# A change to a kernel

A Trainium2 kernel in raw Bass. Each change is traced through the code before it is run; then its result is given, and at the end why.

## The inputs

From the reference program:

~~~python
kernel_name = 'mk_vit_tower_d2_tok_img768_r4_fd49d6'
~~~

The reference program's inputs, by name, type and shape:

~~~text
x: float32 [8, 3, 64, 64]
L0_tok_W0: float32 [64, 48]
L0_tok_b0: float32 [64]
L0_tok_W1: float32 [64, 192]
L0_tok_b1: float32 [64]
L0_tok_W2: float32 [64, 768]
L0_tok_b2: float32 [64]
L0_tok_Wf: float32 [192, 192]
L0_tok_bf: float32 [192]
L0_tok_idx0: int32 [4096]
L0_tok_idx1: int32 [1024]
L0_tok_idx2: int32 [256]
L0_attn_w_in: float32 [576, 192]
L0_attn_w_out: float32 [192, 192]
L0_ffn_router_w: float32 [8, 192]
L0_ffn_w1: float32 [8, 192, 768]
L0_ffn_w2: float32 [8, 768, 192]
L1_attn_W_attn: float32 [192, 576]
L1_attn_b_attn: float32 [576]
L1_attn_P_q: float32 [192, 96]
L1_attn_P_k: float32 [192, 96]
L1_attn_P_v: float32 [192, 96]
L1_attn_W_back: float32 [96, 192]
L1_attn_W_proj: float32 [192, 192]
L1_attn_b_proj: float32 [192]
L1_ffn_Wr: float32 [8, 192]
L1_ffn_W1: float32 [8, 768, 192]
L1_ffn_b1: float32 [8, 768]
L1_ffn_W2: float32 [8, 192, 768]
L1_ffn_b2: float32 [8, 192]
L1_ffn_sW1: float32 [768, 192]
L1_ffn_sb1: float32 [768]
L1_ffn_sW2: float32 [192, 768]
L1_ffn_sb2: float32 [192]
~~~

## The kernel

This version passes the check below. Parts that the changes do not touch are left out, as marked.

~~~python
import concourse.bass as bass
import numpy as np
from concourse import mybir
from contextlib import ExitStack
F32 = mybir.dt.float32
BF16 = mybir.dt.bfloat16
F16 = mybir.dt.float16
I32 = mybir.dt.int32
U32 = mybir.dt.uint32
U8 = mybir.dt.uint8
ALU = mybir.AluOpType
ACT = mybir.ActivationFunctionType
AX = mybir.AxisListType
B, CH, IMG = 8, 3, 64
S, D = 256, 192
T = B * S
P = 128
# ... lines 18 to 20 left out
EMB = 64
H = 12
# ... lines 23 to 25 left out
E, FF = 8, 768
# ... lines 27 to 31 left out
PADDED = 3
AHEAD = 8
class Chain:
    def __init__(self, eng, sem, turn=None, each=0):
        self.eng, self.sem, self.n, self.turn, self.each = eng, sem, 0, turn, each
    def link(self, ins):
        self.n += 1
        ins.then_inc(self.sem, 1)
        self.eng.wait_ge(self.sem, self.n if self.turn is None else self.turn * self.each + self.n)
    def end(self):
        assert self.n == self.each
class Core:
    def __init__(self, nc, ctx):
        self.nc, self.ctx, self.sems, self.kept, self.done = nc, ctx, [], [], []
        self.h = self.sb("h", [P, NT, D], F32)
        self.ident = self.sb("ident", [P, P], F32)
        self.ident16 = self.sb("ident16", [P, P], F16)
        self.identb = self.sb("identb", [P, P], BF16)
        self.stats = self.sb("stats", [P, NT, 6], F32)
        self.scale = self.sb("scale", [P, 6], F32)
# ... lines 52 to 54 left out
    def sb(self, name, shape, dt=F32, ctx=None, side="left"):
        return (ctx or self.ctx).enter_context(self.nc.sbuf_tensor(name, shape, dt, side=side))
    def ps(self, name, shape, dt=F32, ctx=None):
        return (ctx or self.ctx).enter_context(self.nc.psum_tensor(name, shape, dt))
    def sem(self, name):
        self.sems.append(self.nc.alloc_semaphore(name))
        return self.sems[-1]
    def lasting(self, name):
        self.kept.append(self.nc.alloc_semaphore(name))
# ... lines 64 to 71 left out
    def reuse_semaphores(self, last=False):
# ... lines 73 to 77 left out
MATRICES = ("m0_w1", "m0_w2", "m1_w1", "m1_w2", "sh_w1", "sh_w2")
class Weigher:
    def __init__(self, c, a, tag, first, last, ctx, buffers=3, stage=None, places=None, pieces=None, early=0, shared=0):
        self.c, self.a, self.first, self.last = c, a, first, last
# ... lines 82 to 92 left out
        rows, width = src.shape
        return self.places[self.place[n]][0:rows, 0:width], src, self.c.peaks[0:rows, m, e:e + 1]
    def load(self, sp, first=0, last=None):
# ... lines 96 to 104 left out
        src, _, out = self.piece(n)
# ... lines 106 to 108 left out
        src, _, out = self.piece(n)
        self.wait_staged(dve, n)
        self.c.nc.vector.tensor_reduce(out, src, AX.X, ALU.max, apply_absolute_value=True)\
# ... lines 112 to 114 left out
        rows, width = self.a[MATRICES[m]].shape[1:]
# ... lines 116 to 124 left out
        src, _, out = self.in_turn(i, q)
        dve.wait_ge(self.staged[q], i * 16 + 16)
        self.c.nc.vector.tensor_reduce(out, src, AX.X, ALU.max, apply_absolute_value=True)\
# ... lines 128 to 140 left out
        scale, unscale = self.c.scale[:, m], self.c.unscale[:, m]
# ... lines 142 to 148 left out
    COUNT = 2 * E
# ... lines 150 to 163 left out
        self.high, self.low, self.framed, self.differed, self.lowered = (
            c.lasting(f"m0_{n}") for n in ("high", "low", "framed", "differed", "lowered"))
# ... lines 166 to 177 left out
        before = [m for m in range(n) if self.PLACE[m] == self.PLACE[n]]
# ... lines 179 to 189 left out
        src, hi, lo, scale = self.piece(n)
        act.wait_ge(self.staged[self.PLACE[n]], 16 * self.PLACE[0:n + 1].count(self.PLACE[n]))
        act.activation(hi, src, ACT.Identity, scale=scale).then_inc(self.high, 1)
    def difference(self, pe, n, banks):
        src, hi, lo, scale = self.piece(n)
# ... lines 195 to 205 left out
        src, hi, lo, scale = self.piece(n)
# ... lines 207 to 210 left out
        src, hi, lo, scale = self.piece(n)
# ... lines 212 to 221 left out
        self.top = c.sb("a0_top", [P, 8], F32, ctx)
# ... lines 223 to 246 left out
def embed(c, a, scratch, out, proj, xnT, vf, views, scale_of, weigher):
    nc = c.nc
    XS = 4096.0
    EACH = 6
    xn, xs, qk, raw, pad, magic, early, rest = views
    st, sc, top, peak, col, wi = c.stats, proj.sc, proj.top, proj.peak, proj.col, proj.wi
# ... lines 253 to 259 left out
        r0 = rest[:, T + pixels:T + pixels + 2 * B * EMB].rearrange("p (a b f) -> p a b f", a=2, b=B)
        views_of, at = [], 0
        for parts, outer, inner in ((P, 8, B * 12), (P, 2, B * 48), (P, B, 8 * 12), (P, B, 2 * 48), (DC, 2, B * 64),
                                    (DC, B, P)):
# ... lines 264 to 292 left out
        turned, kept, summed, shifted, planted, mixed, zkept, hkept, fused, measured = (
            c.sem(n) for n in ("tok_turned", "tok_kept", "tok_summed", "tok_shifted", "tok_planted", "tok_mixed",
                               "tok_zkept", "tok_hkept", "tok_fused", "tok_measured"))
        folded, wkept, sown, bkept, zset, crossed, widened, raised = (
            c.sem(f"tok_{n}") for n in ("folded", "wkept", "sown", "bkept", "zset", "crossed", "widened", "raised"))
        lower, upper = c.sem("tok_lower"), c.sem("tok_upper")
        chain = c.sem("tok_chain")
# ... lines 300 to 307 left out
        tiles = c.h[:].rearrange("p (b a) d -> p a b d", a=2)
# ... lines 309 to 752 left out
def attention0(c, a, scratch, out, proj, pieces, held):
    nc = c.nc
    RMAX, RABS = bass.bass_isa.ReduceOp.max, bass.bass_isa.ReduceOp.absmax
    sc, top, peak, room, wout, col = proj.sc, proj.top, proj.peak, proj.room, proj.wout, proj.col
    with ExitStack() as s:
# ... lines 758 to 771 left out
        with ExitStack() as s1:
# ... lines 773 to 780 left out
            qk = spare[0:DC, ends[2]:ends[3]].rearrange("p (m t) -> p m t", m=4)
            qki = spare[0:DC, ends[3]:ends[4]].bitcast(BF16).rearrange("p (m t) -> p m t", m=4)
            raw = spare[:, ends[4]:ends[5]].rearrange("p (a g u) -> p a g u", a=2, g=6)
# ... lines 784 to 800 left out
            NR, COUNT, LAST = 6, B * H * 2, 8
# ... lines 802 to 806 left out
            lg, rc, parts, rows, sel = (once[:, places[n]:places[n + 1]] for n in range(5))
            lg = lg.rearrange("p (b h t) -> p b h t", b=B, h=H)
            parts = parts.bitcast(BF16).rearrange("p (b w t) -> p b w t", b=B, t=2)
            rows = rows.bitcast(BF16).rearrange("r (b q) -> r b q", b=B)
            sel = sel.bitcast(BF16).rearrange("r (h q) -> r h q", h=HALFS)
            with ExitStack() as s2:
# ... lines 813 to 815 left out
                fold = c.sb("a0_fold", [P, 2, 8, P], F16, s2)
                pp = c.ps("a0_pp", [P, 2, 4, 2 * S], F32, s2)
                def score(pe, n, k, padded=None):
                    g, img = n % 3, k % B
                    if img < PADDED:
                        if img and padded:
                            pe.wait_ge(padded, 2 * img)
                        for qt in range(2):
                            for j in range(4):
                                r0, t0 = 32 * j, img * S
# ... lines 826 to 839 left out
                scored, read, chain, peaked, reduced, xrounded, lifted, padded, rounded, stored = (
                    c.sem(f"a0m_{n}") for n in ("scored", "read", "chain", "peaked", "reduced", "xrounded", "lifted",
                                                "padded", "rounded", "stored"))
                scored_again = c.sem("a0s_scored")
                with nc.Block(no_gpsimd_drain=True) as block:
# ... lines 845 to 873 left out
                    def _(act):
                        def pad_image(img):
                            t0 = img * S
# ... lines 877 to 884 left out
                        def round_image(img):
                            t0 = img * S
# ... lines 887 to 1043 left out
            with ExitStack() as s2:
# ... lines 1045 to 1049 left out
                copied = c.sem("a0c_copied")
# ... lines 1051 to 1061 left out
                with nc.Block(no_gpsimd_drain=True) as block:
# ... lines 1063 to 1068 left out
                    def _(pe):
                        def shift(i, n):
# ... lines 1071 to 1073 left out
                            for k in range(2):
                                r0 = k * (P // 2)
# ... lines 1076 to 1133 left out
                    def _(dve):
# ... lines 1135 to 1143 left out
                        def fetch(i, par):
                            v.tensor_copy(vnow[:, par], vi[:, bass.ds(i * 4 + 2 * par, 2), :]).then_inc(copied, 1)
# ... lines 1146 to 1176 left out
            with ExitStack() as s2:
# ... lines 1178 to 1192 left out
                pb = c.ps("a0_pb", [P, 2, 1024], BF16, s2)
# ... lines 1194 to 1396 left out
def experts(c, a, scratch, layer, total_d, prepared=None, following=None, back=None, pieces=None):
    nc = c.nc
    L = f"m{layer}"
    HEAD, TAIL, ROW = P, D - P, 2 * D
# ... lines 1401 to 1403 left out
    XS, GATE = 4096.0, float(2 ** 14)
    PRODUCTS = ((0, 0), (0, 1), (1, 0))
    SHARE_HIGH, SHARE_LOW = 3276.0, 0.2 * GATE - 3276.0
    NV, PARTS = 4, 3
    xn_d = scratch["xn"]
    W = 2 * FF
    with ExitStack() as s:
# ... lines 1411 to 1426 left out
        with ExitStack() as s1:
            stage = None if layer else c.sb(f"{L}_stage", [P, W], F32, s1)
            early = c.sb(f"{L}_early", [P, 2, NT * D], F32, s1)
            xn = early[:, 0].rearrange("p (t d) -> p t d", t=NT)
# ... lines 1431 to 1448 left out
            both = c.sb(f"{L}_both", [P, NT + 1, E], BF16, s1)
            ex = c.sb(f"{L}_ex", [P, NT, E], F32, s1)
            den = c.sb(f"{L}_den", [P, NT], F32, s1)
            halves = c.sb(f"{L}_halves", [P, E], F32, s1)
# ... lines 1453 to 1517 left out
            with nc.Block(no_gpsimd_drain=True) as block:
# ... lines 1519 to 1636 left out
                def _(act):
                    act.wait_ge(spread, 1)
                    act.activation(sd[:], rs[:], ACT.Sqrt).then_inc(rooted, 1)
                    def highs(*ns):
# ... lines 1641 to 1711 left out
                def _(dve):
# ... lines 1713 to 1789 left out
                    def mark(z, at, by):
                        shape = [P, NT, COLS]
                        rows = slice(z * NT, (z + 1) * NT)
# ... lines 1793 to 1913 left out
        with ExitStack() as s1:
# ... lines 1915 to 1922 left out
            lowered, downed, stored = ((c.sem(f"{L}f_{n}0"), c.sem(f"{L}f_{n}1"))
# ... lines 1924 to 1935 left out
            with nc.Block(no_gpsimd_drain=True) as block:
# ... lines 1937 to 2111 left out
                def _(dve):
                    v = nc.vector
                    def rows(i, u):
# ... lines 2115 to 2120 left out
                    def hidden(i, u):
                        w = 2 * P if large(i, u) else P
                        for n in range(3):
                            third = slice(n * 2 * w, (n + 1) * 2 * w)
# ... lines 2125 to 2156 left out
class Shared:
    XS = 4096.0
# ... lines 2159 to 2161 left out
    FIRST = ((0, 4), (0, 5), (0, 6), (0, 7), (0, 8), (0, 9), (1, 0), (0, 10), (0, 11), (0, 12), (1, 1), (1, 2),
# ... lines 2163 to 2166 left out
    def __init__(self, c, a, early, pu, xT, b2, ones, ctx):
# ... lines 2168 to 2179 left out
        self.py = c.ps("sh_py", [P, 2, 512], F32, ctx)
        self.loaded = [c.sem(f"sh_loaded{i}") for i in range(4)]
        (self.whigh, self.wlow, self.united, self.split, self.placed, self.upped, self.acted, self.hhigh, self.hlow,
         self.downed, self.added) = (
            c.sem(f"sh_{n}") for n in ("whigh", "wlow", "united", "split", "placed", "upped", "acted", "hhigh", "hlow",
# ... lines 2185 to 2194 left out
    def place_biases(self, sp):
        sp.wait_ge(self.split, 8)
# ... lines 2197 to 2200 left out
    def prepare(self, pool, router):
        c, g = self.c, self.nc.gpsimd
        units = Chain(pool, self.united).link
# ... lines 2204 to 2214 left out
        parts = Chain(pool, self.split).link
        bias, mine, own, scale = self.bb[:, 0:D], self.bb[:, D:D + 1], self.bb[:, D + 1:D + 2], self.bb[:, D + 2:]
# ... lines 2217 to 2224 left out
        src, dst, scale = self.matrices[i]
# ... lines 2226 to 2228 left out
        src, dst, scale = self.matrices[i]
# ... lines 2230 to 2271 left out
    def high(self, act, m):
        n, q = m // FC, m % FC
        act.wait_ge(self.acted, m + 1)
        if n == 1 and q == 0:
            act.wait_ge(self.wlow, 2)
        if n >= 3 and q == 0:
            act.wait_ge(self.downed, 4 * (n - 2))
        act.activation(self.hT[n % 3][:, 0, q, :], self.pu[:, m % 4, :], ACT.Identity, scale=self.hidden_scale)\
           .then_inc(self.hhigh, 1)
    def low(self, dve, m):
        n, q = m // FC, m % FC
        dve.wait_ge(self.hhigh, m + 1)
        self.nc.vector.scalar_tensor_tensor(self.hT[n % 3][:, 1, q, :], self.pu[:, m % 4, :], self.hidden_scale,
                                            self.hT[n % 3][:, 0, q, :], ALU.mult, ALU.subtract).then_inc(self.hlow, 1)
# ... lines 2286 to 2290 left out
class Halves:
    WIDTH = (2 * FF, FC * D)
    COUNT, FRONT, RAW, PARTS = 2 * E, 7, 4, 3
    def __init__(self, c, a, scratch, ctx):
        self.c, self.a, self.scratch = c, a, scratch
        self.raw = c.sb("hv_raw", [P, self.RAW, 2 * FF], F32, ctx)
        self.parts = c.sb("hv_parts", [P, self.PARTS, 2, 2 * FF], F16, ctx)
        self.fetched = [c.sem(f"hv_fetched{i}") for i in range(self.RAW)]
        self.put = [c.sem(f"hv_put{i}") for i in range(self.PARTS)]
        self.highs, self.scaled, self.lowered = (c.sem(f"hv_{n}") for n in ("highs", "scaled", "lowered"))
    def tiles(self, n):
        w = self.WIDTH[n % 2]
        return (self.raw[:, n % self.RAW, 0:w], self.parts[:, n % self.PARTS, :, 0:w],
                self.c.scale[:, 2 + n % 2:3 + n % 2])
    def fetch(self, sp, n):
        if n >= self.COUNT:
            return
        if n >= self.RAW:
            sp.wait_ge(self.lowered, n - self.RAW + 1)
        sp.dma_start(self.tiles(n)[0], self.a["m1_w2" if n % 2 else "m1_w1"][n // 2])\
          .then_inc(self.fetched[n % self.RAW], 16)
    def high(self, act, n):
        raw, parts, scale = self.tiles(n)
        act.wait_ge(self.fetched[n % self.RAW], 16 * (n // self.RAW + 1))
        if n >= self.PARTS:
            self.wait_put(act, n - self.PARTS)
        act.activation(parts[:, 0, :], raw, ACT.Identity, scale=scale).then_inc(self.highs, 1)
    def scale(self, act, n):
        raw, parts, scale = self.tiles(n)
        act.wait_ge(self.highs, n + 1)
        act.activation(raw, raw, ACT.Identity, scale=scale).then_inc(self.scaled, 1)
    def low(self, pool, n):
# ... lines 2323 to 2328 stand in the diff
                     self.tiles(n)[1]).then_inc(self.put[n % self.PARTS], 16)
    def wait_put(self, eng, n):
        eng.wait_ge(self.put[n % self.PARTS], 16 * (n // self.PARTS + 1))
class Folded:
    PARTS = 3
    KS = PARTS * HD1
    def __init__(self, c, a, ctx):
        self.c, self.a = c, a
        self.wa = c.sb("a1_wa", [DC, 2, 3, D + 1], F32, ctx)
        self.pm = c.sb("a1_pm", [DC, 2, 3, DK], F32, ctx)
        self.wb = c.sb("a1_wb", [DC, 2, DK], F32, ctx)
# ... lines 2340 to 2346 stand in the diff
        self.top = c.sb("a1_top", [P, 3], F32, ctx)
        wsc = c.sb("a1_wsc", [P, 4], F32, ctx)
        self.wscale, self.wunscale, self.vscale, self.sscale = (wsc[:, i:i + 1] for i in range(4))
    COUNT = 16 * 7
    def signals(self):
        (self.loaded, self.cleared, self.folded, self.wpeaked, self.wreduced, self.wscaled, self.wfolded, self.whigh,
         self.wlow, self.copied, self.chain) = (
            self.c.sem(f"a1f_{n}") for n in ("loaded", "cleared", "folded", "peaked", "reduced", "scaled", "back",
                                             "high", "low", "copied", "chain"))
    def load(self, sp):
        a = self.a
        for dst, name in ((self.wa, "wa"), (self.pm, "pm"), (self.wb, "wb"), (self.wp, "wp"), (self.rowc, "rowc"),
                          (self.mask, "mask")):
            sp.dma_start(dst[:], a[name]).then_inc(self.loaded, 16)
        sp.dma_start(self.wo[DK:DK + 1, :], a["bproj"]).then_inc(self.loaded, 16)
    def copies(self, part, m):
        rows = DC + m
        src = self.wc1[0:rows, part, m, 0:2 * DK].rearrange("p (h d) -> p h d", h=2 * H)
        return src.unsqueeze(2).to_broadcast([rows, 2 * H, self.PARTS, HD1])
    def triple(self, part, m):
        return self.wch[0:DC + m, part, m, :, :, 0:self.KS].rearrange("p r h (c d) -> p (r h) c d", c=self.PARTS)
    def clear(self, pool):
        pool.memset(self.wch, 0.0).then_inc(self.cleared, 1)
    def fold(self, pe, pq):
        pe.wait_ge(self.loaded, self.COUNT)
        for m in range(2):
# ... lines 2373 to 2378 left out
            last.then_inc(self.folded, 1)
# ... lines 2380 to 2382 left out
        last.then_inc(self.folded, 1)
    def high(self, act, pq):
        act.wait_ge(self.folded, 3)
        act.activation(self.wo[0:DK, :], pq[0:DK, 2, 0:D], ACT.Copy).then_inc(self.wfolded, 1)
        act.wait_ge(self.wscaled, 1)
        for m in range(2):
            act.activation(self.wc1[0:DC + m, 0, m, :], pq[0:DC + m, m, 0:3 * DK], ACT.Identity,
                           scale=self.wscale[0:DC + m]).then_inc(self.whigh, 1)
        act.wait_ge(self.cleared, 1)
        for m in range(2):
            act.wait_ge(self.whigh, m + 1)
            act.activation(self.triple(0, m), self.copies(0, m), ACT.Copy).then_inc(self.copied, 1)
        act.wait_ge(self.wfolded, 1)
        act.wait_ge(self.copied, 4)
# ... lines 2397 to 2400 left out
    def low(self, dve, pq):
        v = self.c.nc.vector
        link = Chain(dve, self.chain).link
        wscale, wunscale = self.wscale, self.wunscale
        link(v.memset(self.top[:], 0.0))
        for m in range(2):
            dve.wait_ge(self.folded, m + 1)
            last = v.tensor_reduce(self.top[0:DC + m, m:m + 1], pq[0:DC + m, m, 0:3 * DK], AX.X, ALU.max,
                                   apply_absolute_value=True)
        link(last)
        v.tensor_reduce(self.top[:, 2:3], self.top[:, 0:2], AX.X, ALU.max).then_inc(self.wpeaked, 1)
        dve.wait_ge(self.wreduced, 1)
        link(v.tensor_scalar(wscale, wscale, 2.0 ** -40, None, ALU.max))
        link(v.tensor_scalar(wunscale.bitcast(I32), wscale.bitcast(I32), 0x7F800000, None, ALU.bitwise_and))
        link(v.tensor_scalar(wunscale, wunscale, 2.0 ** -14, None, ALU.mult))
        v.reciprocal(wscale, wunscale).then_inc(self.wscaled, 1)
        dve.wait_ge(self.wscaled, 1)
        v.tensor_scalar(self.vscale, wunscale, 1.0 / 4096.0, None, ALU.mult)
        v.tensor_scalar(self.sscale, wunscale, wunscale, 2.0 ** 20 / float(HD1) ** 0.5, ALU.mult, ALU.mult)
        link(v.tensor_scalar(self.mask[:], self.mask[:], wscale, wscale, ALU.mult, ALU.mult))
        for m in range(2):
            dve.wait_ge(self.whigh, m + 1)
            v.scalar_tensor_tensor(self.wc1[0:DC + m, 1, m, :], pq[0:DC + m, m, 0:3 * DK], wscale[0:DC + m],
                                   self.wc1[0:DC + m, 0, m, :], ALU.mult, ALU.subtract).then_inc(self.wlow, 1)
        dve.wait_ge(self.cleared, 1)
        for m in range(2):
            dve.wait_ge(self.wlow, m + 1)
            v.tensor_copy(self.triple(1, m), self.copies(1, m)).then_inc(self.copied, 1)
        dve.wait_ge(self.copied, 4)
def attention1(c, a, scratch, weights, back):
    nc = c.nc
    PARTS = 3
    KS = PARTS * HD1
    VW = HD1 + 1
    COLS = 4 * 32
    XS, DOWN, ROW = 4096.0, 2.0 ** -22, float(2 ** 15)
    PRODUCTS = ((0, 0), (0, 1), (1, 0))
    GROUPS = H // 4
    wo, rowc, mask, wch, wc1 = weights.wo, weights.rowc, weights.mask, weights.wch, weights.wc1
    vscale, sscale = weights.vscale, weights.sscale
    with ExitStack() as s:
        vv = c.sb("a1_vv", [P, NT, GROUPS * (COLS + VW)], F32, s)
        cx = c.sb("a1_cx", [P, NT, H, HD1], F32, s)
        halves = Halves(c, a, scratch, s)
# ... lines 2445 to 2450 left out
        with ExitStack() as s1:
            qs = c.sb("a1_qs", [P, GROUPS, T], F16, s1)
            ks = c.sb("a1_ks", [P, GROUPS, T], F16, s1)
            with ExitStack() as s2:
# ... lines 2455 to 2458 left out
                xn = c.sb("a1_xn", [P, NT, D], F32, s2)
# ... lines 2460 to 2473 left out
                with nc.Block(no_gpsimd_drain=True) as block:
# ... lines 2475 to 2552 left out
                    def _(act):
# ... lines 2554 to 2557 left out
                        def x_high(g):
                            act.wait_ge(turned, g + 1)
# ... lines 2560 to 2562 left out
                        def take(i, z0=0, z1=EACH):
                            for z in range(z0, z1):
                                n = i * EACH + z
                                act.wait_ge(multiplied, n + 1)
                                if z < 2 * GROUPS:
                                    r, u = z // GROUPS, scores_before(n)
                                    if u >= 3:
                                        act.wait_ge(kept, u - 2)
# ... lines 2571 to 2604 left out
                    def _(dve):
                        v = nc.vector
                        link = Chain(dve, chain).link
                        def measure(q):
                            quarter = range(4 * q, 4 * q + 4)
# ... lines 2610 to 2618 left out
                        def norm(q):
                            dve.wait_ge(rooted, q + 1)
                            link(v.reciprocal(rs[:, 4 * q:4 * q + 4], sd[:, 4 * q:4 * q + 4]))
                            for t in range(4 * q, 4 * q + 4):
                                v.tensor_scalar(xn[:, t, :], c.h[:, t, :], mv[:, t, 0:1], rs[:, t:t + 1],
                                                ALU.subtract, ALU.mult).then_inc(normed, 1)
# ... lines 2625 to 2630 left out
                        def take(i, z0=0, z1=2 * GROUPS):
                            for z in range(z0, z1):
# ... lines 2633 to 2635 left out
                                v.scalar_tensor_tensor((qs, ks)[r][:, g, i * 512:(i + 1) * 512], pq[:, n % 4, :],
                                                       DOWN, him[:, u % 3, :], ALU.mult, ALU.subtract)\
                                 .then_inc(kept, 1)
# ... lines 2639 to 2659 left out
                        for n in range(2):
                            weigher.weigh(dve, n)
                        take(3)
                        weigher.offer(dve)
# ... lines 2664 to 2672 stand in the diff
                sent = (c.sem("a1r_sent0"), c.sem("a1r_sent1"))
                moved = c.sem("a1r_moved")
                def put_rows(sp, part):
                    t0, t1 = (img * S for img in SPANS[part])
                    sp.dma_start(rows_d[:, t0:t1], rows[:, t0:t1]).then_inc(moved, 16)
                def take_rows(sp, part):
# ... lines 2679 to 2751 stand in the diff
                                        r0, at0 = 32 * hh, img * S
                                        nc.tensor.matmul(pa[:, j, hh, qt * P:(1 + 2 * qt) * P],
# ... lines 2754 to 2798 stand in the diff
                UNITS = H // HG
                e = c.sb("a1_e", [P, 4, HG, 3 * P], F32, s2)
                flat = c.sb("a1_flat", [P, 2, S], F32, s2)
                inv = c.sb("a1_inv", [P, 2, 2, 4, GROUPS], F32, s2)
                pb = c.ps("a1_pb", [P, 2, HG, 512], F32, s2)
                pc = c.ps("a1_pc", [P, 2, 2, S], F32, s2)
                scored, mixed, copied, turned, inverted, taken = (
                    c.sem(f"a1c_{n}") for n in ("scored", "mixed", "copied", "turned", "inverted", "taken"))
                raised = (c.sem("a1c_raised0"), c.sem("a1c_raised1"))
                with nc.Block(no_gpsimd_drain=True) as block:
                    @block.sync
# ... lines 2810 to 2815 stand in the diff
                            j, img = n % 2, n // UNITS
                            at0 = img * S
                            if n % UNITS == 0 and img in (0, LATE):
                                pe.wait_ge(sent[0 if img == 0 else 1], 16 * 4)
                            pe.wait_ge(raised[j], n // 2)
                            for kt in range(2):
                                for hh in range(HG):
# ... lines 2823 to 2838 stand in the diff
                            pe.wait_ge(raised[n % 2], n // 2 + 1)
                            if n % UNITS == 0 and img >= 2:
                                pe.wait_ge(taken, 2 * (img - 1))
                            for kt in range(2):
                                for hh in range(HG):
                                    h = HG * (n % UNITS) + hh
                                    r0 = 32 * (h % 4)
                                    last = nc.tensor.matmul(pc[r0:r0 + 32, img % 2, 0, kt * P:S],
                                                            columns_of(2 * img + kt, h),
                                                            e[:, n % 4, hh, 2 * kt * P:(2 + kt) * P],
                                                            start=(kt == 0 and h < 4), stop=(kt == 1 and h >= H - 4))
                            last.then_inc(mixed, 1)
                        def turn_context(img):
                            pe.wait_ge(copied, img + 1)
# ... lines 2853 to 2855 left out
                            last.then_inc(turned, 1)
                        score(0)
                        score(1)
                        for n in range(UNITS * B):
# ... lines 2860 to 2866 stand in the diff
                    def _(act):
                        scale = act.alloc_register("a1_scale")
                        act.reg_load(scale, sscale[0:1, :].bitcast(I32))
                        for n in range(UNITS * B):
                            act.wait_ge(scored, n + 1)
                            if n >= 4:
                                act.wait_ge(mixed, n - 3)
                            act.activation(e[:, n % 4], pb[:, n % 2, :, 0:3 * P], ACT.Exp, scale=scale)\
                               .then_inc(raised[n % 2], 1)
# ... lines 2876 to 2885 stand in the diff
                            for t in range(2):
                                last = v.reciprocal(inv[:, j, t], rows_of[:, t, :, :, HD1])
                            last.then_inc(inverted, 1)
                            dve.wait_ge(inverted, img + 1)
                            for t in range(2):
                                v.tensor_tensor(cx[:, 2 * img + t].rearrange("p (u j) d -> p j u d", j=4),
                                                rows_of[:, t, :, :, 0:HD1],
                                                inv[:, j, t].unsqueeze(3).to_broadcast([P, 4, GROUPS, HD1]),
                                                ALU.mult).then_inc(taken, 1)
                        dve.wait_ge(taken, 2 * B)
        with ExitStack() as s1:
# ... lines 2897 to 2899 left out
            turned, kept, multiplied, added, oneset, measured = (
                c.sem(f"a1o_{n}") for n in ("turned", "kept", "multiplied", "added", "oneset", "measured"))
            c.retire()
            with nc.Block(no_gpsimd_drain=True) as block:
                @block.tensor
                def _(pe):
                    for g in range(4):
# ... lines 2907 to 2910 left out
                        last.then_inc(turned, 1)
                    pe.wait_ge(oneset, 1)
                    for t in range(NT):
                        pe.wait_ge(kept, t // 4 + 1)
# ... lines 2915 to 2919 left out
                def _(act):
                    for g in range(4):
                        act.wait_ge(turned, g + 1)
                        act.activation(cT[0:DK, g * 512:(g + 1) * 512], pt[0:DK, g, :], ACT.Copy).then_inc(kept, 1)
# ... lines 2924 to 2937 left out
def program(nc, a, out, scratch):
    with ExitStack() as ctx:
        c = Core(nc, ctx)
        split = ExitStack()
# ... lines 2942 to 2954 left out
        c.reuse_semaphores(last=True)
def interpolation(n_in, n_out):
    pos = np.clip((np.arange(n_out, dtype=np.float32) + np.float32(0.5)) * np.float32(n_in / n_out)
                  - np.float32(0.5), 0, n_in - 1).astype(np.float32)
    low = np.floor(pos).astype(np.int32)
    high = np.minimum(low + 1, n_in - 1)
# ... lines 2961 to 2965 left out
def layout(i):
    bfloat16 = np.dtype("bfloat16")
# ... lines 2968 to 3004 left out
    shared = (np.arange(E + 1) == E).astype(np.float32)
# ... lines 3006 to 3010 left out
    cols = 2 * big + small
    firsts = np.concatenate([np.arange(big), big + np.arange(small) // 2])
    seconds = np.concatenate([np.full(big, 99), small - 1 - np.arange(small)])
    f["iota"] = np.broadcast_to(np.stack([firsts, seconds]).astype(np.float32), (P, 2, big + small))
    f["empty"] = (T + np.arange(P)[:, None] + P * (np.arange(cols) % 2)).astype(np.float32)
    f["iota16"] = np.broadcast_to(np.arange(P), (P, P)).astype(np.float16)
    f["numbers"] = np.broadcast_to(np.arange(P)[None, :, None], (P, P, 2 * NT)).astype(np.float16).reshape(P, P * 2 * NT)
    f["names"] = (np.tile(np.arange(NT) * P, 2)[None] + np.arange(P)[:, None] - T // 2).astype(np.float16)
    f["tri"] = np.triu(np.ones((P, P)), 1).astype(bfloat16)
    f["one"] = np.ones((P, P), bfloat16)
    wa = np.concatenate([i["L1_attn_W_attn"], i["L1_attn_b_attn"][None]], 0)
    f["wa"] = wa.T.reshape(3, 2, DC, D + 1).transpose(2, 1, 0, 3)
    pm = np.stack([i["L1_attn_P_q"], i["L1_attn_P_k"], i["L1_attn_P_v"]], 1)
    f["pm"] = pm.reshape(2, DC, 3, DK).transpose(1, 0, 2, 3)
    f["wb"] = i["L1_attn_W_back"].T.reshape(2, DC, DK).transpose(1, 0, 2)
# ... lines 3026 to 3033 stand in the diff
    rowc[:, 1] = (row // HD1 == 1) * 2.0 ** -22
    rowc[:, 3] = (row // HD1 == 3) * -(2.0 ** 15)
# ... lines 3036 to 3042 stand in the diff
    from concourse.bass_utils import run_bass_kernel_spmd as run
    nc = bacc.Bacc("TRN2", target_bir_lowering=False, num_devices=1)
    arrays = {f"in_{k}": v for k, v in layout({k: np.asarray(v) for k, v in inputs.items()}).items()}
    a = {k[3:]: nc.dram_tensor(k, v.shape, mybir.dt.from_np(v.dtype), kind="ExternalInput").ap()
         for k, v in arrays.items()}
    scratch = {k: nc.dram_tensor(f"{k}_d", shape, dt).ap() for k, (shape, dt) in SCRATCH.items()}
# ... lines 3049 to 3052 left out
~~~

## The check

Each version is built for the chip and then run in the instruction-level simulator with its race detector on. The run must end, and the outputs must be finite and agree with the reference within bounds. A version can fail by a data race, a semaphore race, a deadlock, NaN or inf, wrong values, a read of memory that it has not written, or a refusal by the build. The simulator fills memory that was never written with NaN and refuses most reads of bytes that still belong to an earlier tile.

## Change 1, to the kernel above

~~~diff
--- before.py
+++ after.py
@@ -2323,6 +2323,14 @@
         raw, parts, scale = self.tiles(n)
         pool.wait_ge(self.scaled, n + 1)
         self.c.nc.gpsimd.tensor_tensor(parts[:, 1, :], raw, parts[:, 0, :], ALU.subtract).then_inc(self.lowered, 1)
+    def split(self, dve, n):
+        raw, parts, scale = self.tiles(n)
+        dve.wait_ge(self.fetched[n % self.RAW], 16 * (n // self.RAW + 1))
+        self.wait_put(dve, n - self.PARTS)
+        self.c.nc.vector.tensor_scalar(parts[:, 0, :], raw, scale, None, ALU.mult).then_inc(self.highs, 1)
+        dve.wait_ge(self.highs, n + 1)
+        self.c.nc.vector.scalar_tensor_tensor(parts[:, 1, :], raw, scale, parts[:, 0, :], ALU.mult, ALU.subtract)\
+            .then_inc(self.lowered, 1)
     def store(self, sp, n):
         sp.wait_ge(self.lowered, n + 1)
         sp.dma_start(self.scratch["w2h" if n % 2 else "w1h"][n // 2].rearrange("p (r w) -> p r w", r=2),
@@ -2340,7 +2348,7 @@
         self.wp = c.sb("a1_wp", [DC, 2, D], F32, ctx)
         self.wo = c.sb("a1_wo", [DK + 1, D], F32, ctx)
         self.rowc = c.sb("a1_rowc", [P, 4], F32, ctx)
-        self.mask = c.sb("a1_mask", [P, 5, P], BF16, ctx)
+        self.mask = c.sb("a1_mask", [P, 2, 4, P], BF16, ctx)
         self.room = c.sb("a1_room", [P, 8 * H * 32 + 12 * DK], F16, ctx)
         self.wch = self.room[0:DC + 1, 0:8 * H * 32].rearrange("p (w k r h d) -> p w k r h d", w=2, k=2, r=2, h=H)
         self.wc1 = self.room[0:DC + 1, 8 * H * 32:].rearrange("p (w k d) -> p w k d", w=2, k=2)
@@ -2664,9 +2672,8 @@
                         weigher.scales(dve, link)
                         dve.wait_ge(kept, 8 * GROUPS)
             with ExitStack() as s2:
-                neg = c.sb("a1_neg", [P, B, 2, H], F32, s2)
-                parts = c.sb("a1_parts", [P, B, 2, 4, PARTS, GROUPS], F16, s2)
-                rows = c.sb("a1_rows", [PARTS * H, T], F16, s2)
+                parts = c.sb("a1_parts", [P, B, 2, 4, GROUPS], F16, s2)
+                rows = c.sb("a1_rows", [H, T], F16, s2)
                 rows_d = scratch["rows"]
                 LATE = 5
                 SPANS = ((0, LATE), (LATE, B))
@@ -2679,73 +2686,58 @@
                     t0, t1 = (img * S for img in SPANS[part])
                     sp.wait_ge(moved, 16 * (part + 1))
                     for j in range(4):
-                        n = j * PARTS * GROUPS
-                        sp.dma_start(qs[32 * j + KS:32 * j + KS + PARTS, :, t0:t1],
-                                     rows_d[n:n + PARTS * GROUPS, t0:t1].rearrange("(r g) t -> r g t", r=PARTS))\
+                        sp.dma_start(qs[32 * j + KS:32 * j + KS + 1, :, t0:t1],
+                                     rows_d[j * GROUPS:(j + 1) * GROUPS, t0:t1].unsqueeze(0))\
                           .then_inc(sent[part], 16)
                 def diagonal(bank):
                     return bank.rearrange("p (x c) -> p x c", c=S)[:, :, 0:P]
-                masks = mask[:, 0:1, :].to_broadcast([P, 2, P])
+                def forbid(bank, r0, major, b):
+                    rows32, cols = slice(r0, r0 + 32), slice(32 * b, 32 * (b + 1))
+                    return nc.tensor.matmul(diagonal(bank)[:, :, cols], mask[rows32, major, b, :],
+                                            c.identb[rows32, rows32].unsqueeze(1).to_broadcast([32, 2, 32]),
+                                            start=False, stop=(b == 3))
                 with ExitStack() as s3:
+                    low = c.sb("a1_low", [P, 2, 2, 4, 3 * P], F16, s3)
+                    fold = c.sb("a1_fold", [P, 2, 2, 4, 2, P // 2], F16, s3)
+                    spare = c.sb("a1_spare", [1, 1], F16, s3)
                     pa = c.ps("a1_pa", [P, 2, 4, 512], F32, s3)
-                    scored, chain, split, turned, kept, pchain, warm = (
-                        c.sem(f"a1m_{n}") for n in ("scored", "chain", "split", "turned", "kept", "pchain", "warm"))
-                    read = (c.sem("a1m_read0"), c.sem("a1m_read1"))
-                    LAST = [GROUPS * img1 - 1 for _, img1 in SPANS]
-                    HOMES = (1 - LAST[0] % 2, 0)
+                    scored, copied, folded, found, turned, kept, warm = (
+                        c.sem(f"a1m_{n}") for n in ("scored", "copied", "folded", "found", "turned", "kept", "warm"))
+                    ALL = GROUPS * B
+                    FIRST, AFTER = GROUPS * LATE, GROUPS * LATE + 5
+                    HOMES = (AFTER + 1) % 2, ALL % 2
                     def bank(part):
                         img0, img1 = SPANS[part]
-                        return pa[0:PARTS * H, HOMES[part]].rearrange("r a b -> r (a b)").bitcast(F16)[
-                            :, 0:(img1 - img0) * S]
+                        return pa[0:H, HOMES[part]].rearrange("r a b -> r (a b)").bitcast(F16)[:, 0:(img1 - img0) * S]
                     with nc.Block(no_gpsimd_drain=True) as block:
-                        def split_maxima(eng, g, link, part):
-                            img0, img1 = SPANS[part]
-                            n = LAST[part]
-                            eng.wait_ge(read[n % 2], n // 2 + 1)
-                            eng.wait_ge(read[(n - 1) % 2], (n - 1) // 2 + 1)
-                            top = neg[:, img0:img1].rearrange("p b t (g j) -> p (b t) g j", j=4)
-                            def third(r):
-                                return parts[:, img0:img1, :, :, r, :].rearrange("p b t j g -> p (b t) g j")
-                            link(g.tensor_scalar(neg[:, img0:img1], neg[:, img0:img1], 1.0 / ROW, None, ALU.mult))
-                            for r in range(2):
-                                link(g.tensor_copy(third(r), top))
-                                link(g.tensor_tensor(top, top, third(r), ALU.subtract))
-                            g.tensor_copy(third(2), top).then_inc(split, 1)
                         @block.sync
                         def _(sp):
-                            for n in range(Halves.FRONT - 1, Halves.COUNT):
-                                halves.store(sp, n)
-                                halves.fetch(sp, n + 4)
-                                if n == Halves.COUNT - 4:
-                                    sp.wait_ge(kept, 1)
-                                    put_rows(sp, 0)
-                                if n == Halves.COUNT - 3:
-                                    take_rows(sp, 0)
+                            halves.store(sp, Halves.FRONT - 1)
+                            halves.fetch(sp, Halves.FRONT + 3)
+                            sp.wait_ge(kept, 1)
+                            put_rows(sp, 0)
+                            take_rows(sp, 0)
                         @block.scalar
                         def _(act):
-                            for n in range(Halves.FRONT, Halves.COUNT):
-                                halves.high(act, n)
-                                halves.scale(act, n)
-                                if n == Halves.COUNT - 4:
-                                    t0, t1 = (img * S for img in SPANS[0])
-                                    act.wait_ge(turned, 1)
-                                    act.activation(rows[:, t0:t1], bank(0), ACT.Copy).then_inc(kept, 1)
-                            act.wait_ge(kept, 2)
-                            act.activation(parts[0:1, 0, 0, 0, 0, 0:1], neg[0:1, 0, 0, 0:1], ACT.Exp)\
-                               .then_inc(warm, 1)
+                            for n in range(ALL):
+                                act.wait_ge(scored, n + 1)
+                                if n >= 4:
+                                    act.wait_ge(folded, 3 * (n // 2 - 2) + 2)
+                                act.activation(low[:, n // 2 % 2, n % 2], pa[:, n % 2, :, 0:3 * P], ACT.Copy,
+                                               scale=1.0 / ROW).then_inc(copied, 1)
+                            act.wait_ge(found, 1)
+                            act.activation(spare[:], parts[0:1, 0, 0, 0, 0:1], ACT.Exp).then_inc(warm, 1)
                             act.wait_ge(warm, 1)
                         @block.gpsimd
                         def _(pool):
-                            for n in range(Halves.FRONT - 1, Halves.COUNT):
-                                if n == Halves.COUNT - 5:
-                                    split_maxima(pool, nc.gpsimd, Chain(pool, pchain).link, 0)
-                                halves.low(pool, n)
+                            halves.low(pool, Halves.FRONT - 1)
                         @block.tensor
                         def _(pe):
                             def score(n):
                                 j, img, g = n % 2, n // GROUPS, n % GROUPS
-                                pe.wait_ge(read[j], n // 2)
-                                if n == LAST[0] + 5:
+                                if n >= 2:
+                                    pe.wait_ge(copied, n - 1)
+                                if n == AFTER + 1:
                                     pe.wait_ge(kept, 1)
                                 for qt in range(2):
                                     for hh in range(4):
@@ -2754,45 +2746,65 @@
                                                          qs[r0:r0 + KS, g, at0 + qt * P:at0 + (qt + 1) * P],
                                                          ks[r0:r0 + KS, g, at0:at0 + P * (qt + 1)],
                                                          start=(qt == 0), stop=False)
-                                for hh in range(4):
-                                    last = nc.tensor.matmul(diagonal(pa[:, j, hh]), c.identb[:], masks,
-                                                            start=False, stop=True)
+                                for b in range(4):
+                                    for hh in range(4):
+                                        last = forbid(pa[:, j, hh], 32 * hh, 0, b)
                                 last.then_inc(scored, 1)
-                            def turn_maxima(part):
+                            def turn_maxima(part, units):
                                 img0, img1 = SPANS[part]
-                                pe.wait_ge(split, part + 1)
-                                if part == 0:
-                                    pe.wait_ge(read[HOMES[0]], (LAST[0] + 3) // 2 + 1)
+                                pe.wait_ge(found, GROUPS * img1)
+                                pe.wait_ge(copied, units)
                                 for k, t in enumerate(range(2 * img0, 2 * img1)):
                                     last = nc.tensor.transpose(
                                         bank(part)[:, k * P:(k + 1) * P],
-                                        parts[:, t // 2, t % 2].rearrange("p j r g -> p (j r g)"), c.ident16[:])
+                                        parts[:, t // 2, t % 2].rearrange("p j g -> p (j g)"), c.ident16[:])
                                 last.then_inc(turned, 1)
-                            for n in range(GROUPS * B):
+                            for n in range(ALL):
                                 score(n)
-                                if n == LAST[0] + 4:
-                                    turn_maxima(0)
-                            turn_maxima(1)
+                                if n == AFTER:
+                                    turn_maxima(0, AFTER)
+                            turn_maxima(1, ALL)
                         @block.vector
                         def _(dve):
                             v = nc.vector
-                            link = Chain(dve, chain).link
+                            def narrow(p):
+                                dve.wait_ge(copied, 2 * p + 2)
+                                both = low[:, p % 2]
+                                v.tensor_tensor(both[:, :, :, P:2 * P], both[:, :, :, P:2 * P],
+                                                both[:, :, :, 2 * P:3 * P], ALU.max).then_inc(folded, 1)
+                            def halve(p):
+                                dve.wait_ge(folded, 3 * p + 1)
+                                both = low[:, p % 2, :, :, 0:2 * P].rearrange("p u h (t c) -> p (u h) t c", t=2)
+                                v.tensor_tensor(fold[:, p % 2].rearrange("p u h t c -> p (u h) t c"),
+                                                both[:, :, :, 0:P // 2], both[:, :, :, P // 2:P], ALU.max)\
+                                 .then_inc(folded, 1)
+                            def quarter(p):
+                                dve.wait_ge(folded, 3 * p + 2)
+                                both = fold[:, p % 2].rearrange("p u h t c -> p (u h t) c")
+                                v.tensor_tensor(both[:, :, 0:P // 4], both[:, :, 0:P // 4], both[:, :, P // 4:P // 2],
+                                                ALU.max).then_inc(folded, 1)
                             def maxima(n):
-                                j, img, g = n % 2, n // GROUPS, n % GROUPS
-                                dve.wait_ge(scored, n + 1)
-                                for qt in range(2):
-                                    last = v.tensor_reduce(
-                                        neg[:, img, qt, 4 * g:4 * g + 4], pa[:, j, :, qt * P:(1 + 2 * qt) * P],
-                                        AX.X, ALU.max, negate=True)
-                                last.then_inc(read[j], 1)
+                                p, img, g = n // 2, n // GROUPS, n % GROUPS
+                                dve.wait_ge(folded, 3 * p + 3)
+                                v.tensor_reduce(parts[:, img, :, :, g],
+                                                fold[:, p % 2, n % 2, :, :, 0:P // 4].rearrange("p h t c -> p t h c"),
+                                                AX.X, ALU.max, negate=True).then_inc(found, 1)
                             def keep_maxima(part):
                                 t0, t1 = (img * S for img in SPANS[part])
                                 dve.wait_ge(turned, part + 1)
                                 v.tensor_copy(rows[:, t0:t1], bank(part)).then_inc(kept, 1)
-                            for n in range(GROUPS * B):
-                                maxima(n)
-                            dve.wait_ge(split, 1)
-                            split_maxima(dve, v, link, 1)
+                            for p in range(ALL // 2):
+                                narrow(p)
+                                if p >= 1:
+                                    maxima(2 * p - 2)
+                                halve(p)
+                                if p >= 1:
+                                    maxima(2 * p - 1)
+                                quarter(p)
+                                if p == AFTER // 2 - 1:
+                                    keep_maxima(0)
+                            maxima(ALL - 2)
+                            maxima(ALL - 1)
                             keep_maxima(1)
                             dve.wait_ge(kept, 2)
                 HG = 3
@@ -2810,6 +2822,9 @@
                     def _(sp):
                         put_rows(sp, 1)
                         take_rows(sp, 1)
+                        for n in range(Halves.FRONT, Halves.COUNT):
+                            halves.store(sp, n)
+                            halves.fetch(sp, n + 4)
                     @block.tensor
                     def _(pe):
                         def score(n):
@@ -2823,16 +2838,12 @@
                                     h = HG * (n % UNITS) + hh
                                     r0, g = 32 * (h % 4), h // 4
                                     nc.tensor.matmul(pb[:, j, hh, 2 * kt * P:(2 + kt) * P],
-                                                     ks[r0:r0 + KS + PARTS, g, at0 + kt * P:at0 + (kt + 1) * P],
-                                                     qs[r0:r0 + KS + PARTS, g, at0 + kt * P:at0 + S],
+                                                     ks[r0:r0 + KS + 1, g, at0 + kt * P:at0 + (kt + 1) * P],
+                                                     qs[r0:r0 + KS + 1, g, at0 + kt * P:at0 + S],
                                                      start=(kt == 0), stop=False)
                             for b in range(4):
                                 for hh in range(HG):
-                                    r0 = 32 * ((HG * (n % UNITS) + hh) % 4)
-                                    last = nc.tensor.matmul(
-                                        diagonal(pb[:, j, hh])[:, :, 32 * b:32 * (b + 1)], mask[r0:r0 + 32, 1 + b, :],
-                                        c.identb[r0:r0 + 32, r0:r0 + 32].unsqueeze(1).to_broadcast([32, 2, 32]),
-                                        start=False, stop=(b == 3))
+                                    last = forbid(pb[:, j, hh], 32 * ((HG * (n % UNITS) + hh) % 4), 1, b)
                             last.then_inc(scored, 1)
                         def mix(n):
                             img = n // UNITS
@@ -2860,7 +2871,7 @@
                             if n + 2 < UNITS * B:
                                 score(n + 2)
                             mix(n)
-                            if n % UNITS == 0 and n > 0:
+                            if n % UNITS == 2 and n > UNITS:
                                 turn_context(n // UNITS - 1)
                         turn_context(B - 1)
                     @block.scalar
@@ -2876,10 +2887,15 @@
                     @block.vector
                     def _(dve):
                         v = nc.vector
+                        piece = Halves.COUNT - B + 1
+                        for n in range(Halves.FRONT, piece):
+                            halves.split(dve, n)
                         for img in range(B):
                             j = img % 2
                             dve.wait_ge(mixed, UNITS * (img + 1))
                             v.tensor_copy(flat[:, j, :], pc[:, j, 0, :]).then_inc(copied, 1)
+                            if img < B - 1:
+                                halves.split(dve, piece + img)
                             dve.wait_ge(turned, img + 1)
                             rows_of = pc[:, j, 1, :].rearrange("p (t j x) -> p t j x", t=2, j=4)[:, :, :, 0:GROUPS * VW]\
                                 .rearrange("p t j (u d) -> p t j u d", u=GROUPS)
@@ -3026,8 +3042,8 @@
     f["wp"] = i["L1_attn_W_proj"].reshape(2, DC, D).transpose(1, 0, 2)
     f["bproj"] = i["L1_attn_b_proj"][None]
     future = np.triu(np.full((P, P), -1e4 * HD1 ** 0.5 * 2.0 ** -20), 1)
-    by_column = [np.tile(future[32 * b:32 * (b + 1)], (4, 1)) for b in range(4)]
-    f["mask"] = np.stack([future, *by_column], 1).astype(bfloat16)
+    f["mask"] = np.stack([np.stack([np.tile(m[32 * b:32 * (b + 1)], (4, 1)) for b in range(4)], 1)
+                          for m in (future.T, future)], 1).astype(bfloat16)
     row = np.arange(P) % 32
     rowc = np.zeros((P, 4), np.float32)
     rowc[:, 0] = (row // HD1 == 2) * 2.0 ** -22
@@ -3036,7 +3052,7 @@
     f["rowc"] = rowc
     return {k: np.ascontiguousarray(v) for k, v in f.items()}
 OUT_SHAPE = (T + 2 * P, D)
-SCRATCH = {"rows": ((36, T), F16), "qk": ((2 * D, T), BF16), "qk0": ((2 * D, PADDED * S), F32), "xn": ((T + 2 * P, 2 * D), F16), "h": ((T + 2 * P, D), F32),
+SCRATCH = {"rows": ((H, T), F16), "qk": ((2 * D, T), BF16), "qk0": ((2 * D, PADDED * S), F32), "xn": ((T + 2 * P, 2 * D), F16), "h": ((T + 2 * P, D), F32),
            "w1h": ((E, P, 4 * FF), F16), "w2h": ((E, P, 2 * FC * D), F16)}
 def kernel(**inputs):
     import concourse.bacc as bacc
~~~

### Trace

1. Hunks in order.
- `Halves.split`: new VectorE routine; `raw`, `parts`, semaphores `fetched`, `put`, `highs`, `lowered`.
- `mask` becomes [P,2,4,P].
- `neg` removed; `parts` [P,B,2,4,GROUPS], `rows` [H,T].
- `take_rows` sends one row per quadrant. New `forbid`, `low`, `fold`, `spare`; semaphores `copied`, `folded`, `found`; ALL=24, AFTER=20, HOMES=(1,0).
- Sync stores piece 6 and fetches piece 10 only; ScalarE copies `pa` into `low`; GpSimd does `low(6)` only.
- PE: new waits in `score`, masks through `forbid`, `turn_maxima(part, units)`.
- VectorE: `narrow`, `halve`, `quarter`, `maxima`, `keep_maxima`.
- Second block: sync stores pieces 7..15; contraction `KS + 1`; `turn_context` moves to `n % UNITS == 2`; VectorE calls `split`.
- Host `mask` layout; scratch `rows` (H,T).

2. PE against ScalarE on `pa`. `score(n)` writes slot n%2 (4 banks) after `copied >= n-1`, so copy n-2 of the same slot is complete. The copy of n waits `scored >= n+1`. Columns 0:128 (qt 0) and 128:384 (qt 1) are written and 0:384 is read. Is a wait value skipped? `copied` has one incrementer in order; n=2 waits 1, n=23 waits 22. Closed.

3. Row tiles in `forbid`. Bank hh receives score matmuls from rows `32*hh` and mask matmuls from rows `32*hh`: one row tile per bank. The Trainium skill, "PSUM — Partial Sum Buffer", forbids different row tiles writing one bank at once; in the first block none do. `start=(qt == 0)` clears the bank's bits, qt 1 overwrites its columns, the masks add onto columns 0:128 and 256:384, which are the diagonal blocks. Output [128,2,32] at q, c = `mask[k, 0, b, q]` with k=c, = `future.T[32b+k, q]` = `future[q, 32b+k]`: masks key > query with the query on partitions. For `pb`, major 1 equals the old `by_column`. Both agree.

4. `low` reuse. Copy n writes `low[:, n//2 % 2, n%2]`, last used by pair p-2 with p=n//2. `folded` counts 3 per pair: narrow 3p+1, halve 3p+2, quarter 3p+3. The wait `3 * (n // 2 - 2) + 2` is halve(p-2), the last reader: n=4 waits 2, n=23 waits 29. `narrow(p)` waits `copied >= 2p+2`. Sound.

5. `fold` reuse. `halve(p)` writes `fold[p%2]`, read by `maxima(2p-4)` and `maxima(2p-3)` in trip p-1. No wait on `found` precedes it. Is the write ordered after those reads? `maxima(2p-3)` precedes `quarter(p-1)` on VectorE; `maxima(2p-2)` waits `folded >= 3(p-1)+3`, the completion of `quarter(p-1)`, before `halve(p)`. The VectorE queue is strict FIFO, and this wait on a later instruction of the same engine gives the order. For p=2: maxima(0), (1) in trip 1, quarter(1) gives 6, maxima(2) waits 6, then halve(2).

6. Turning the maxima. `turn_maxima(0, 20)` follows `score(20)` (slot 0) and writes slot 1, 12 partitions, 1280 fp16 = 2560 bytes, two banks. It waits `found >= 15` and `copied >= 20` (copy 19 of slot 1 done). `maxima(14)` runs in trip p=8, needing `copied >= 18`. `keep_maxima(0)` at p=9 follows narrow(9), needing `copied >= 20`; copy 19 needs `folded >= 23` (halve(7)). No cycle. `score(21)` waits `kept >= 1` before rewriting slot 1. ScalarE meanwhile reads slot 0 only. Part 1 waits `found >= 24`, `copied >= 24`, writes slot 0. The transposes use the full array into banks earlier written by row tiles, ordered by the `copied` waits.

7. Row layout and values. `parts` order (j g) gives row j*3+g; `rows_d[j*3:(j+1)*3]` lands on partition `32j+KS`, group g, head h=4g+j. Matches. `rowc[:, 3]` supplies -2^15 on the key rows where `row // HD1 == 3`; the sign chain is as before, with 1/ROW now applied in the copy. The shift is one fp16 value per query and cancels in the division by the summed column. Can the fp16 copy overflow? The old code cast the scaled maximum to fp16, but now masked entries are cast too. Mask value: with HD1=8 (`L1_attn_P_q` has 96 columns, H = 12), 1e4*8^0.5*2^-20 ≈ 0.027 times wscale². wscale brings the peak weight to 2^14..2^15; a peak near 0.25 gives wscale ≈ 2^16, so 0.027*2^32/2^15 ≈ 3500; a peak near 2^-5 gives 2^19, and 0.027*2^38/2^15 ≈ 226000, above 65504, so -inf in `low`. The peak of the folded weights and bias is not printed. A -inf would be discarded by max, since each row holds its finite diagonal entry. This remains open only as an intermediate inf.

8. `spare` Exp reads `parts[0:1,0,0,0,0:1]` after `found >= 1`, written by `maxima(0)` (img 0, g 0). Nothing rewrites it. Written before read.

9. Pieces in the second block. `piece = 16-8+1 = 9`: split 7, 8 first, then 9..15 for img 0..6. `lowered` is 7 after the first block's `low(6)`; split(n) brings n+1. `highs` is 7 on entry provided pieces 0..6 were raised earlier, as the old loop from FRONT implies. split(7): `fetched[3] >= 32`, `wait_put(4)`; split(9): `wait_put(6)` = `put[0] >= 48`, stored in block one. Sync: store(n) waits `lowered >= n+1`; fetch(n+4) waits `lowered >= n+1`. split(11) needs fetch(11), issued after store(7). `raw` reuse is guarded by `lowered`, `parts` reuse by `put`. Sync first runs `take_rows(1)`, which needs only `moved >= 32`. No cycle.

10. Semaphore use on `fetched` and `put`: each slot has one DMA in flight, since fetch(n+4) follows split(n), which waited fetch n; store(n) follows split(n), which waited store n-3. `moved`: put_rows(1) is issued after the wait for 16. The final waits on stores 13..15 lie in lines left out; the semaphores `moved` and `sent` already cross these blocks.

11. Later `turn_context`. UNITS=4; turn_context(img) now follows mix(4img+6), for n=6..30, img 0..6; n=2 is excluded by `n > UNITS`. It writes bank `pc[img%2]`, waiting `copied >= img+1`; mix of img+1 writes the other bank. mix(4(img+2)) waits `taken >= 2(img+1)`, which needs turned(img), issued earlier on PE. VectorE's copy of img+1 needs `mixed >= 4img+8`, after its taken(img). `flat[j]` rewrite at img+2 follows the `turned` wait. No cycle, no bank overlap.

12. Space. `low` 2*2*4*384*2 = 12288 bytes, `fold` 2*2*4*2*64*2 = 4096, `mask` +768, `neg` and `parts` shrink by 1536: about +15.6 KiB. Live then, among others: `vv` 16*3*137*4 ≈ 26 KB, `raw` 24576, `hv_parts` 18432, `qs`+`ks` 24576, `h` 12288, `rows` 4096. The following block holds `e` at 18432 bytes, larger than this growth, in the room that `low`, `fold` and `spare` give back when `s3` closes. It fits.

13. Weighing. No certain fault appears. Open points: a possible -inf in `low` from the masked fp16 copy, and the unprinted closing waits on the last stores. The riskiest new access is `halve(p)` overwriting `fold` read by `maxima`, closed by `dve.wait_ge(folded, 3 * p + 3)`. The forecast is a pass.

Verdict before the run: it passes the check (chance of passing: 66 in 100).

### Result

The version passed the check. It also gave the right result on a Trainium2 chip.

## Why change 1 passed

A near version failed with a data race:

~~~text
RaceCondition: Single-core race (core 0)
WRITE(a1_low) without proper synchronization with prior op READ(a1_low) which is DVE instruction #920, but this WRITE is only synchronized with DVE instructions through #917.
Prior Instruction I-8990 : DVE TensorTensor wait:S[a1m_folded]>=31 out=[dt.float16@a1_fold_set:[[2048, 128], [1, 1024]]] in=[dt.float16@a1_low_set:[[6144, 128], [384, 8], [128, 2], [1, 64]], dt.float16@a1_low_set+64:[[6144, 128], [384, 8], [128, 2], [1, 64]]] op=AluOpType.max  update:S[a1m_folded]++1
[cut]
~~~

From that version to this one:

~~~diff
--- before.py
+++ after.py
@@ -2700,4 +2700,5 @@
                     low = c.sb("a1_low", [P, 2, 2, 4, 3 * P], F16, s3)
                     fold = c.sb("a1_fold", [P, 2, 2, 4, 2, P // 2], F16, s3)
+                    spare = c.sb("a1_spare", [1, 1], F16, s3)
                     pa = c.ps("a1_pa", [P, 2, 4, 512], F32, s3)
                     scored, copied, folded, found, turned, kept, warm = (
@@ -2726,5 +2727,5 @@
                                                scale=1.0 / ROW).then_inc(copied, 1)
                             act.wait_ge(found, 1)
-                            act.activation(low[0:1, 0, 0, 0, 0:1], parts[0:1, 0, 0, 0, 0:1], ACT.Exp).then_inc(warm, 1)
+                            act.activation(spare[:], parts[0:1, 0, 0, 0, 0:1], ACT.Exp).then_inc(warm, 1)
                             act.wait_ge(warm, 1)
                         @block.gpsimd
~~~

The weakest place is the last ScalarE instruction of the maxima block, an `ACT.Exp` whose output no printed line reads. The rule comes from the message and from the Trainium skill, "Trainium Architecture — The Big Picture": engines synchronize only through semaphores, so a write must wait for an earlier reader on another engine.

The near version wrote `low[0:1, 0, 0, 0, 0:1]`. I-8990 waits `a1m_folded >= 31`, reads `a1_low` from offset 0 and writes `a1_fold`. That is `halve(10)`, since 3*10+1 = 31, on slot 0, and it covers that element.

ScalarE never waits for it. Its highest `folded` wait is 3*(11-2)+2 = 29 at n=23, `halve(10)` completes at 32, and `act.wait_ge(found, 1)` covers only `maxima(0)` and what VectorE issued before it. Instruction #917 is likely `keep_maxima(0)`, reached through `pe.wait_ge(kept, 1)` and `scored`; `narrow(10)` and `maxima(18)` follow it, then `halve(10)` as #920.

Here `act.activation(spare[:], parts[0:1, 0, 0, 0, 0:1], ACT.Exp)` writes `a1_spare`, which no other printed line touches. The remaining writes to `low` by ScalarE are the copies, each held from n=4 on by `act.wait_ge(folded, 3 * (n // 2 - 2) + 2)` until `halve` has read that slot. The near version on a chip: not run.

The trace in hindsight. Step 12's growth adds up to 15616 bytes, which is 15.25 KiB, not 15.6 KiB. Steps 2, 4, 5, 6, 9 and 11 decided the forecast, and their counts hold. Step 8 checked only the source of the Exp, not its destination, and step 13 ranked `fold` riskiest, while the near version broke at that destination.

Step 7 rested on an unprinted weight peak and the unprinted use of `rowc[:, 3]`. Step 9's entry values of `highs` and `lowered`, step 10's closing waits and step 12's total rested on left-out lines.

The result settles space, deadlock and the last stores, and shows that the fp16 copy of masked scores does no harm on these inputs; other weights are not run.

To carry over. When a change adds or moves an instruction whose output is thrown away, check its destination like any other write: compare what the engine's waits cover with the counts at which the buffer's earlier readers and writers, on any engine, complete, or confirm that the tile is its own.
